# Semaphore wait targets split into a per-trip factor and a constant, with waits on one semaphore merged

A Trainium2 kernel in raw Bass, reviewed for correctness before it was run.

## The reference

~~~python
import numpy as np
import jax
import jax.numpy as jnp
def _softmax(x, axis=-1):
    return jax.nn.softmax(x, axis=axis)
def _gelu(x):
    return jax.nn.gelu(x, approximate=True)
def _silu(x):
    return jax.nn.silu(x)
def _sigmoid(x):
    return jax.nn.sigmoid(x)
def _layernorm(x, axis=-1, eps=1e-05):
    m = jnp.mean(x, axis=axis, keepdims=True)
    v = jnp.var(x, axis=axis, keepdims=True)
    return (x - m) / jnp.sqrt(v + eps)
def _scatter_add(tgt, idx, src, axis=0):
    return tgt.at[idx].add(src)
def _segment_sum(src, seg, n):
    return jax.ops.segment_sum(src, seg, n)
kernel_name = 'mk_flamingo_gated_d1_seqx_r4_8274e6'
def setup_inputs(seed: int=0):
    np.random.seed(seed)
    _w = jnp.asarray
    def _rec_inputs():
        import jax
        import jax.numpy as jnp
        _rk = jax.random.key(seed)
        x = 7.22e-05 + 1 * jax.random.normal(jax.random.fold_in(_rk, 1), (32, 256, 256), jnp.float32)
        _lenS = 256 - jax.random.randint(jax.random.fold_in(_rk, 7), (32,), 0, max(1, 256 // 4) + 1, jnp.int32)
        _lenS2 = 256 - jax.random.randint(jax.random.fold_in(_rk, 8), (32,), 0, max(1, 256 // 4) + 1, jnp.int32)
        _ctx_1024P = jax.random.normal(jax.random.fold_in(_rk, 11), (32, 16, 256), jnp.float32)
        _ctx_1024c = jax.random.dirichlet(jax.random.fold_in(_rk, 511), 0.3 * jnp.ones((16,), jnp.float32), (32, 256))
        _ctx_1024t = jnp.einsum('bsk,bkd->bsd', _ctx_1024c, _ctx_1024P)
        _ctx_1024t = _ctx_1024t * jax.lax.rsqrt(jnp.mean(jnp.square(_ctx_1024t)) + 1e-12) * 0.953939
        ctx_1024 = 4.13588e-05 + 0.999923 * (_ctx_1024t + 0.3 * jax.random.normal(jax.random.fold_in(_rk, 611), (32, 256, 256), jnp.float32))
        _g = jax.random.normal(jax.random.fold_in(_rk, 9001), (2, 1), jnp.float32)
        _g = jnp.sign(_g) * jnp.maximum(jnp.abs(_g), 1.0) + (_g == 0) * 1.0
        g_xattn = _g[0]
        g_ffn = _g[1]
        return (x, ctx_1024, g_xattn, g_ffn)
    x, ctx_1024, g_xattn, g_ffn = _rec_inputs()
    def _L0_xattn_setup():
        import jax, jax.numpy as jnp
        import numpy as np
        D_MODEL = 256
        NUM_HEADS = 16
        KERNEL_EPS = 0.0001
        NORM_STAB = 1e-06
        def _performer_forward(query, key, value, random_features):
            B, L, dm = query.shape
            h = NUM_HEADS
            d = dm // h
            m = random_features.shape[1]
            def split_heads(x):
                return x.reshape(B, L, h, d).transpose(0, 2, 1, 3)
            q, k, v = (split_heads(query), split_heads(key), split_heads(value))
            scale = dm ** (-0.25)
            q = q * scale
            k = k * scale
            proj_q = jnp.einsum('bhld,dm->bhlm', q, random_features)
            proj_k = jnp.einsum('bhld,dm->bhlm', k, random_features)
            h_q = -0.5 * jnp.sum(q * q, axis=-1, keepdims=True)
            h_k = -0.5 * jnp.sum(k * k, axis=-1, keepdims=True)
            q_stab = h_q
            k_stab = jnp.max(h_k)
            q_kernel = jnp.exp(h_q + (proj_q - q_stab))
            k_kernel = jnp.exp(h_k + (proj_k - k_stab))
            nc = m ** (-0.5)
            q_prime = nc * (q_kernel + KERNEL_EPS)
            k_prime = nc * (k_kernel + KERNEL_EPS)
            qp = q_prime.transpose(2, 0, 1, 3)
            kp = k_prime.transpose(2, 0, 1, 3)
            vp = v.transpose(2, 0, 1, 3)
            def step(carry, inp):
                S, Z = carry
                qt, kt, vt = inp
                S = S + kt[..., :, None] * vt[..., None, :]
                Z = Z + kt
                num = jnp.einsum('bhm,bhmd->bhd', qt, S)
                den = jnp.einsum('bhm,bhm->bh', qt, Z)
                return ((S, Z), (num, den))
            S0 = jnp.zeros((B, h, m, d), q_prime.dtype)
            Z0 = jnp.zeros((B, h, m), q_prime.dtype)
            _, (nums, dens) = jax.lax.scan(step, (S0, Z0), (qp, kp, vp))
            nums = nums.transpose(1, 2, 0, 3)
            dens = dens.transpose(1, 2, 0)[..., None]
            extreme = (jnp.abs(dens) <= NORM_STAB).astype(dens.dtype)
            dens = dens + 2.0 * NORM_STAB * extreme
            out = nums / dens
            return out.transpose(0, 2, 1, 3).reshape(B, L, dm)
        key = jax.random.key(seed)
        k1, k2, k3, k4 = jax.random.split(key, 4)
        B, L = (4, 512)
        d_head, m = (D_MODEL // NUM_HEADS, 64)
        return {'query': jax.random.normal(k1, (B, L, D_MODEL), jnp.float32), 'key': jax.random.normal(k2, (B, L, D_MODEL), jnp.float32), 'value': jax.random.normal(k3, (B, L, D_MODEL), jnp.float32), 'random_features': jax.random.normal(k4, (d_head, m), jnp.float32)}
    _L0_xattn_all = _L0_xattn_setup()
    _L0_xattn_in = {k: v for k, v in _L0_xattn_all.items() if k in ('random_features',)}
    del _L0_xattn_all
    def _L0_ffn_setup():
        import jax, jax.numpy as jnp
        import numpy as np
        D = 256
        H = 16
        HD = D // H
        L = 64
        E = 8
        B, T = (4, 512)
        EPS = 1e-06
        def _glorot(k, shape):
            fan_in, fan_out = (shape[-2], shape[-1])
            lim = np.sqrt(6.0 / (fan_in + fan_out)).astype(np.float32)
            return jax.random.uniform(k, shape, jnp.float32, -lim, lim)
        def _rmsnorm(x, gamma):
            return gamma * x * jax.lax.rsqrt(jnp.mean(x * x, axis=-1, keepdims=True) + EPS)
        key = jax.random.key(seed)
        ks = jax.random.split(key, 8)
        return {'x': jax.random.normal(ks[0], (B, T, D), jnp.float32), 'gamma1': jnp.ones((D,), jnp.float32), 'Wq': _glorot(ks[1], (D, D)), 'bq': jnp.zeros((D,), jnp.float32), 'Wdown': _glorot(ks[2], (D, L)), 'bdown': jnp.zeros((L,), jnp.float32), 'Wup': _glorot(ks[3], (L, 2 * D)), 'bup': jnp.zeros((2 * D,), jnp.float32), 'Wo': _glorot(ks[4], (D, D)), 'bo': jnp.zeros((D,), jnp.float32), 'gamma2': jnp.ones((D,), jnp.float32), 'Wg': _glorot(ks[5], (D, E)), 'bg': jnp.zeros((E,), jnp.float32), 'We': _glorot(ks[6], (E, D, D))}
    _L0_ffn_all = _L0_ffn_setup()
    _L0_ffn_in = {k: v for k, v in _L0_ffn_all.items() if k in ('gamma1', 'Wq', 'bq', 'Wdown', 'bdown', 'Wup', 'bup', 'Wo', 'bo', 'gamma2', 'Wg', 'bg', 'We')}
    del _L0_ffn_all
    return {'x': x, 'ctx_1024': ctx_1024, 'g_xattn': g_xattn, 'g_ffn': g_ffn, 'L0_xattn_random_features': _L0_xattn_in['random_features'], 'L0_ffn_gamma1': _L0_ffn_in['gamma1'], 'L0_ffn_Wq': _L0_ffn_in['Wq'], 'L0_ffn_bq': _L0_ffn_in['bq'], 'L0_ffn_Wdown': _L0_ffn_in['Wdown'], 'L0_ffn_bdown': _L0_ffn_in['bdown'], 'L0_ffn_Wup': _L0_ffn_in['Wup'], 'L0_ffn_bup': _L0_ffn_in['bup'], 'L0_ffn_Wo': _L0_ffn_in['Wo'], 'L0_ffn_bo': _L0_ffn_in['bo'], 'L0_ffn_gamma2': _L0_ffn_in['gamma2'], 'L0_ffn_Wg': _L0_ffn_in['Wg'], 'L0_ffn_bg': _L0_ffn_in['bg'], 'L0_ffn_We': _L0_ffn_in['We']}
def reference(x, ctx_1024, g_xattn, g_ffn, L0_xattn_random_features, L0_ffn_gamma1, L0_ffn_Wq, L0_ffn_bq, L0_ffn_Wdown, L0_ffn_bdown, L0_ffn_Wup, L0_ffn_bup, L0_ffn_Wo, L0_ffn_bo, L0_ffn_gamma2, L0_ffn_Wg, L0_ffn_bg, L0_ffn_We):
    import jax
    import jax.numpy as jnp
    def _L0_xattn_ref(query, key, value, random_features):
        import jax, jax.numpy as jnp
        import numpy as np
        D_MODEL = 256
        NUM_HEADS = 16
        KERNEL_EPS = 0.0001
        NORM_STAB = 1e-06
        def _performer_forward(query, key, value, random_features):
            B, L, dm = query.shape
            h = NUM_HEADS
            d = dm // h
            m = random_features.shape[1]
            def split_heads(x):
                return x.reshape(B, L, h, d).transpose(0, 2, 1, 3)
            q, k, v = (split_heads(query), split_heads(key), split_heads(value))
            scale = dm ** (-0.25)
            q = q * scale
            k = k * scale
            proj_q = jnp.einsum('bhld,dm->bhlm', q, random_features)
            proj_k = jnp.einsum('bhld,dm->bhlm', k, random_features)
            h_q = -0.5 * jnp.sum(q * q, axis=-1, keepdims=True)
            h_k = -0.5 * jnp.sum(k * k, axis=-1, keepdims=True)
            q_stab = h_q
            k_stab = jnp.max(h_k)
            q_kernel = jnp.exp(h_q + (proj_q - q_stab))
            k_kernel = jnp.exp(h_k + (proj_k - k_stab))
            nc = m ** (-0.5)
            q_prime = nc * (q_kernel + KERNEL_EPS)
            k_prime = nc * (k_kernel + KERNEL_EPS)
            qp = q_prime.transpose(2, 0, 1, 3)
            kp = k_prime.transpose(2, 0, 1, 3)
            vp = v.transpose(2, 0, 1, 3)
            def step(carry, inp):
                S, Z = carry
                qt, kt, vt = inp
                S = S + kt[..., :, None] * vt[..., None, :]
                Z = Z + kt
                num = jnp.einsum('bhm,bhmd->bhd', qt, S)
                den = jnp.einsum('bhm,bhm->bh', qt, Z)
                return ((S, Z), (num, den))
            S0 = jnp.zeros((B, h, m, d), q_prime.dtype)
            Z0 = jnp.zeros((B, h, m), q_prime.dtype)
            _, (nums, dens) = jax.lax.scan(step, (S0, Z0), (qp, kp, vp))
            nums = nums.transpose(1, 2, 0, 3)
            dens = dens.transpose(1, 2, 0)[..., None]
            extreme = (jnp.abs(dens) <= NORM_STAB).astype(dens.dtype)
            dens = dens + 2.0 * NORM_STAB * extreme
            out = nums / dens
            return out.transpose(0, 2, 1, 3).reshape(B, L, dm)
        return _performer_forward(query, key, value, random_features)
    def _L0_ffn_ref(x, gamma1, Wq, bq, Wdown, bdown, Wup, bup, Wo, bo, gamma2, Wg, bg, We):
        import jax, jax.numpy as jnp
        import numpy as np
        D = 256
        H = 16
        HD = D // H
        L = 64
        E = 8
        B, T = (4, 512)
        EPS = 1e-06
        def _glorot(k, shape):
            fan_in, fan_out = (shape[-2], shape[-1])
            lim = np.sqrt(6.0 / (fan_in + fan_out)).astype(np.float32)
            return jax.random.uniform(k, shape, jnp.float32, -lim, lim)
        def _rmsnorm(x, gamma):
            return gamma * x * jax.lax.rsqrt(jnp.mean(x * x, axis=-1, keepdims=True) + EPS)
        b, t = (x.shape[0], x.shape[1])
        h = _rmsnorm(x, gamma1)
        q = (h @ Wq + bq).reshape(b, t, H, HD)
        kv = ((h @ Wdown + bdown) @ Wup + bup).reshape(b, t, H, 2 * HD)
        k, v = jnp.split(kv, 2, axis=-1)
        att = jnp.einsum('bthd,btgd->bthg', q, k) / np.sqrt(HD).astype(np.float32)
        att = jax.nn.softmax(att, axis=-1)
        out = jnp.einsum('bthg,btgd->bthd', att, v).reshape(b, t, D)
        x = x + (out @ Wo + bo)
        h2 = _rmsnorm(x, gamma2)
        gate = jax.nn.softmax(h2 @ Wg + bg, axis=-1)
        combined = jnp.einsum('btd,edf,bte->btf', h2, We, gate)
        return x + combined
    x = x + jnp.tanh(g_xattn[0]) * _L0_xattn_ref(_layernorm(x, axis=-1), ctx_1024, ctx_1024, L0_xattn_random_features)
    x = x + jnp.tanh(g_ffn[0]) * _L0_ffn_ref(_layernorm(x, axis=-1), L0_ffn_gamma1, L0_ffn_Wq, L0_ffn_bq, L0_ffn_Wdown, L0_ffn_bdown, L0_ffn_Wup, L0_ffn_bup, L0_ffn_Wo, L0_ffn_bo, L0_ffn_gamma2, L0_ffn_Wg, L0_ffn_bg, L0_ffn_We)
    return x
_drawn_inputs = setup_inputs
def setup_inputs(seed=0):
    import zlib
    import numpy as np
    out = dict(_drawn_inputs(seed))
    spreads = {'L0_ffn_gamma1': (1.0, 0.2),
     'L0_ffn_bq': (0.0, 0.341),
     'L0_ffn_bdown': (0.0, 0.322),
     'L0_ffn_bup': (0.0, 0.1),
     'L0_ffn_bo': (0.0, 0.1),
     'L0_ffn_gamma2': (1.0, 0.2),
     'L0_ffn_bg': (0.0, 0.1)}
    factors = {}
    for name, (base, spread) in spreads.items():
        noise = np.random.default_rng([zlib.crc32(name.encode()), seed]).standard_normal(out[name].shape)
        drawn = base * np.exp(spread * noise) if base else spread * noise
        out[name] = jnp.asarray(drawn.astype(out[name].dtype))
    for name, factor in factors.items():
        out[name] = (out[name] * factor).astype(out[name].dtype)
    return out
~~~

## The kernel before

This version passed the check below.

Parts that the change does not touch are left out, as marked.

~~~python
from contextlib import ExitStack
import concourse.bass as bass
from concourse import mybir
F32 = mybir.dt.float32
F32R = mybir.dt.float32r
ALU = mybir.AluOpType
ACT = mybir.ActivationFunctionType
AX = mybir.AxisListType
P = 128
NB, L, D = 32, 256, 256
T = L // P
C = D // P
H, HD = 16, 16
M = 64
PAIRS = H * M // P
QUADS = H // 4
E = 8
R = 64
KERNEL_EPS, NORM_STAB = 1e-4, 1e-6
LN_EPS, RMS_EPS = 1e-5, 1e-6
QK_SCALE = D ** -0.25
CH = 4
SEPARATE_WAIT = {("dve", "aggr"), ("pe", "small"), ("pool", "scalar"), ("sp", "")}
class Step:
    def __init__(self, name, eng, ns, waits, run, dma=False, kind=""):
        self.name, self.eng, self.ns, self.waits, self.run, self.dma = name, eng, ns, waits, run, dma
        self.kind = kind
class Batch:
    def __init__(self, i, k):
        self.i, self.k, self.par = i, k, k % 2
    def times(self, c, add=0):
        return self.i * (2 * c) + (self.k * c + add)
    def pair_no(self):
        return self.i + self.k // 2
    def before(self, n):
        return Batch(self.i, self.k - n)
    def is_before_first(self, n):
        return isinstance(self.i, int) and 2 * self.i + self.k - n < 0
class Stream:
    def __init__(self, key, steps, new_sem):
        self.key, self.steps = key, steps
        self.per_batch, self.place, self.sems = {}, {}, {}
        for s in steps:
            if s.dma:
                self.sems[s.name] = [new_sem(f"{key}_{s.name}_{p}") for p in range(2)]
                continue
            self.per_batch[s.eng] = self.per_batch.get(s.eng, 0) + 1
            self.place[s.name] = self.per_batch[s.eng]
            if s.eng not in self.sems:
                self.sems[s.eng] = new_sem(f"{key}_{s.eng}")
        self.by_name = {s.name: s for s in steps}
    def target(self, name, batch):
        s = self.by_name[name]
        if s.dma:
            return self.sems[name][batch.par], (batch.pair_no() + 1) * 16
        return self.sems[s.eng], batch.times(self.per_batch[s.eng], self.place[name])
    def emit(self, step, eng, batch, streams):
        waited = False
        for w in step.waits:
            name = w.rstrip("-")
            back = len(w) - len(name)
            key, name = name.split(".")
            at = batch if key in "PFA" else Batch(0, 0)
            if at.is_before_first(back):
                continue
            sem, value = streams[key].target(name, at.before(back))
            if waited and step.eng == "sp":
                eng.nop(nofuse=True)
            eng.wait_ge(sem, value)
            waited = waited or not isinstance(value, int)
        if waited and (step.eng, step.kind) in SEPARATE_WAIT:
            eng.nop(nofuse=True)
        last = step.run(eng, batch)
        if step.dma:
            last.then_inc(self.sems[step.name][batch.par], 16)
        else:
            last.then_inc(self.sems[step.eng], 1)
def merged(lists):
    free, done, order = {}, {}, []
    heads = [0] * len(lists)
    while any(h < len(l) for h, (_, l) in zip(heads, lists)):
        best = None
        for n, (key, l) in enumerate(lists):
            if heads[n] < len(l):
                s = l[heads[n]]
                start = max([free.get(s.eng, 0)] + [done.get(w, 0) for w in s.waits])
                if best is None or start < best[0]:
                    best = (start, n, key, s)
        start, n, key, s = best
        heads[n] += 1
        free[s.eng] = start + s.ns
        done[f"{key}.{s.name}"] = start + s.ns + 150
        order.append((key, s))
    return order
class Ring:
    def __init__(self, key, banks, readers):
        self.key, self.banks, self.readers, self.n = key, banks, readers, 0
        assert len(readers) % banks == 0
    def take(self, reader):
        n = self.n
        self.n += 1
        assert self.readers[n] == reader, (n, self.readers[n], reader)
        before = n - self.banks
        name = self.readers[before % len(self.readers)]
        return n % self.banks, f"{self.key}.{name}" + ("-" if before < 0 else "")
def build(nc, x_d, ctx_d, gx_d, gf_d, rf_d, g1_d, wq_d, bq_d, wdn_d, bdn_d, wup_d, bup_d,
          wo_d, bo_d, g2_d, wg_d, bg_d, we_d, out_d):
    ctx = ExitStack()
    with ctx:
        def sb(name, shape, dt=F32):
            return ctx.enter_context(nc.sbuf_tensor(name, shape, dt))
        def sem(name):
            return ctx.enter_context(nc.semaphore(name))
        ctx.enter_context(nc.allow_non_contiguous_dma(reason="a few small parameter vectors"))
        p_ps = ctx.enter_context(nc.psum_tensor("p_ps", [P, 3, 512], F32))
        n_ps = ctx.enter_context(nc.psum_tensor("n_ps", [P, 2, 512], F32))
        f_ps = ctx.enter_context(nc.psum_tensor("f_ps", [P, 3, 512], F32))
        ident = sb("ident", [P, P])
        causal = sb("causal", [P, P])
        sel_tok = sb("sel_tok", [P, 2])
        neg_half = sb("neg_half", [P, 4])
        wf_hi, wf_lo = sb("wf_hi", [P, 4, P], F32R), sb("wf_lo", [P, 4, P], F32R)
        h_sel = sb("h_sel", [R, PAIRS, P], F32R)
        wqkv_hi, wqkv_lo = sb("wqkv_hi", [P, C, 3 * D], F32R), sb("wqkv_lo", [P, C, 3 * D], F32R)
        wo_hi, wo_lo = sb("wo_hi", [P, C, D], F32R), sb("wo_lo", [P, C, D], F32R)
        wg_hi, wg_lo = sb("wg_hi", [P, C, P], F32R), sb("wg_lo", [P, C, P], F32R)
        we_hi, we_lo = sb("we_hi", [P, C, E * D], F32R), sb("we_lo", [P, C, E * D], F32R)
        b_qkv = sb("b_qkv", [P, 3 * D])
        b_o = sb("b_o", [P, D])
        b_g = sb("b_g", [P, E])
        tanh_x, tanh_f = sb("tanh_x", [P, 1]), sb("tanh_f", [P, 1])
        g_cols = sb("g_cols", [P, 2])
        hk = sb("hk", [P, NB * T, H])
        hk_min, hk_col, stab = sb("hk_min", [P, 1]), sb("hk_col", [P, 1]), sb("stab", [P, 1])
        streams = {}
        early = ExitStack()
        stage = early.enter_context(nc.sbuf_tensor("stage", [P, C * E * D], F32))
        c_chunk = [early.enter_context(nc.sbuf_tensor(f"c_chunk{p}", [P, CH * T, D], F32)) for p in range(2)]
        stage_q = early.enter_context(nc.sbuf_tensor("stage_q", [P, C, D], F32))
        stage_o = early.enter_context(nc.sbuf_tensor("stage_o", [P, C, D], F32))
        qkv32 = early.enter_context(nc.sbuf_tensor("qkv32", [P, C, 3 * D], F32))
        stage_o2 = early.enter_context(nc.sbuf_tensor("stage_o2", [P, 2 * D], F32))
        early.close()
        bn6f, mvf = sb("bn6f", [P, T, 6]), sb("mvf", [P, T, 2])
        var_f, r_f = sb("var_f", [P, 2, T]), sb("r_f", [P, 2, T])
        y, yb, hn = sb("y", [P, T, D]), sb("yb", [P, T, D]), sb("hn", [P, T, D])
        ht_hi, ht_lo = sb("ht_hi", [P, C, L], F32R), sb("ht_lo", [P, C, L], F32R)
        qkv = sb("qkv", [P, T, 3 * D])
        q_t, k_t, v_t = sb("q_t", [P, H, 32]), sb("k_t", [P, H, 32]), sb("v_t", [P, HD, 32])
        q_bd = sb("q_bd", [P, T, H, 32])
        s_max, s_sub = sb("s_max", [P, 32]), sb("s_sub", [P, 32, H])
        s_exp, s_sum, s_rec = sb("s_exp", [P, 32, H]), sb("s_sum", [P, 32]), sb("s_rec", [P, 32])
        p_bd, p_t = sb("p_bd", [P, 32, T, H]), sb("p_t", [P, 32, 32])
        o_tok = sb("o_tok", [P, T, D])
        ot_hi, ot_lo = sb("ot_hi", [P, C, L], F32R), sb("ot_lo", [P, C, L], F32R)
        y2 = sb("y2", [P, T, D])
        ms, r2 = sb("ms", [P, T]), sb("r2", [P, T])
        h2n = sb("h2n", [P, T, D])
        h2_hi, h2_lo = sb("h2_hi", [P, C, L], F32R), sb("h2_lo", [P, C, L], F32R)
        gl = sb("gl", [E, L])
        ga, gb, gate = sb("ga", [P, T, E]), sb("gb", [P, T, E]), sb("gate", [P, T, E])
        gm, gr = sb("gm", [P, T]), sb("gr", [P, T])
        acc = [[sb(f"acc{t}_{n}", [P, D]) for n in range(2)] for t in range(T)]
        outb = [sb(f"outb{n}", [P, T, D]) for n in range(2)]
        stage_d = sb("stage_d", [P, C, R])
        stage_u = sb("stage_u", [R, 2 * D])
        stage_g = sb("stage_g", [P, C, P])
        stage_f = sb("stage_f", [P, 4, P])
        wdn_t = sb("wdn_t", [R, C, P])
        bdn_col, bdn_wide = sb("bdn_col", [R, 1]), sb("bdn_wide", [R, P])
        gamma1, gamma2 = sb("gamma1", [P, C]), sb("gamma2", [P, C])
        W = []
        def w(name, eng, waits, run, dma=False):
            W.append(Step(name, eng, 100, waits, run, dma))
        def const_tri(e, b):
            return e.affine_select(out=causal[:, :], in_=causal[:, :], compare_op=ALU.is_ge, fill=0.0,
                                   base=0, pattern=[[1, P]], channel_multiplier=-1)
        w("zero_id", "pool", [], lambda e, b: e.memset(ident[:, :], 0.0))
        w("one_tri", "pool", [], lambda e, b: e.memset(causal[:, :], 1.0))
        w("zero_f", "dve", [], lambda e, b: e.memset(stage_f[:, :, :], 0.0))
        w("zero_g", "dve", [], lambda e, b: e.memset(stage_g[:, :, :], 0.0))
        w("half", "dve", [], lambda e, b: e.memset(neg_half[:, :], -0.5))
        w("ident", "pool", ["W.zero_id"], lambda e, b: e.affine_select(
            out=ident[:, :], in_=ident[:, :], compare_op=ALU.not_equal, fill=1.0, base=0,
            pattern=[[-1, P]], channel_multiplier=1))
        w("tri", "pool", ["W.one_tri"], const_tri)
        w("h_sel", "dve", ["W.ident"], lambda e, b: e.tensor_tensor(
            h_sel[:, :, :].rearrange("p a (e m) -> p (a e) m", m=M),
            ident[0:R, 0:H].unsqueeze(2).to_broadcast([R, H, M]),
            ident[0:R, 32:32 + H].unsqueeze(2).to_broadcast([R, H, M]), ALU.add))
        loads = [
            ("ld_gx", lambda: (g_cols[:, 0:1], gx_d.rearrange("(a n) -> a n", a=1).to_broadcast([P, 1]))),
            ("ld_gf", lambda: (g_cols[:, 1:2], gf_d.rearrange("(a n) -> a n", a=1).to_broadcast([P, 1]))),
            ("ld_g1", lambda: (gamma1[:, :], g1_d.rearrange("(c p) -> p c", p=P))),
            ("ld_g2", lambda: (gamma2[:, :], g2_d.rearrange("(c p) -> p c", p=P))),
            ("ld_q", lambda: (stage_q[:, :, :], wq_d.rearrange("(c p) n -> p c n", p=P))),
            ("ld_dn", lambda: (stage_d[:, :, :], wdn_d.rearrange("(c p) n -> p c n", p=P))),
            ("ld_bdn", lambda: (bdn_col[:, :], bdn_d.rearrange("(p a) -> p a", a=1))),
            ("ld_up", lambda: (stage_u[:, :], wup_d)),
            ("ld_bq", lambda: (b_qkv[:, 0:D], bq_d.rearrange("(a n) -> a n", a=1).to_broadcast([P, D]))),
            ("ld_bup", lambda: (b_qkv[:, D:3 * D], bup_d.rearrange("(a n) -> a n", a=1).to_broadcast([P, 2 * D]))),
            ("ld_o", lambda: (stage_o[:, :, :], wo_d.rearrange("(c p) n -> p c n", p=P))),
            ("ld_bo", lambda: (b_o[:, :], bo_d.rearrange("(a n) -> a n", a=1).to_broadcast([P, D]))),
            ("ld_bg", lambda: (b_g[:, :], bg_d.rearrange("(a n) -> a n", a=1).to_broadcast([P, E]))),
        ]
        for name, ops in loads:
            w(name, "act", [], lambda e, b, ops=ops: e.dma_start(*ops()), dma=True)
        w("ld_g", "act", ["W.zero_g"], lambda e, b: e.dma_start(
            stage_g[:, :, 0:E], wg_d.rearrange("(c p) n -> p c n", p=P)), dma=True)
        for c in range(C):
            w(f"ld_e{c}", "act", [], lambda e, b, c=c: e.dma_start(
                stage[:, c * E * D:(c + 1) * E * D].rearrange("p (e f) -> p e f", e=E),
                we_d[:, c * P:(c + 1) * P, :].rearrange("e p f -> p e f")), dma=True)
        for h in range(8):
            w(f"ld_f{h}", "act", ["W.zero_f"], lambda e, b, h=h: e.dma_start(
# ... lines 216 to 272 left out
        A = []
        A.append(Step("load", "sp", 100, ["A.square--"], lambda e, b: e.dma_start(
            c_chunk[b.par][:, :, :],
            ctx_d[bass.ds(b.times(CH), CH), :, :].rearrange("b (t p) d -> p (b t) d", p=P)), dma=True))
        A.append(Step("square", "act", 1900, ["A.load"], lambda e, b: e.activation(
            c_chunk[b.par][:, :, :], c_chunk[b.par][:, :, :], ACT.Square, scale=QK_SCALE)))
        A.append(Step("sum", "dve", 2200, ["A.square"], lambda e, b: e.tensor_reduce(
            hk[:, bass.ds(b.times(CH * T), CH * T), :],
            c_chunk[b.par][:, :, :].rearrange("p n (h d) -> p n h d", d=HD), AX.X, ALU.add)))
        A[0].waits = ["A.sum--"]
        S = []
        last_chunk = NB // CH - 1
        def s(name, eng, waits, run):
            S.append(Step(name, eng, 100, waits, run))
        s("min", "dve", ["A.end"], lambda e, b: e.tensor_reduce(
            hk_min[:, :], hk[:, :, :], AX.XY, ALU.min))
        s("col", "dve", ["S.min"], lambda e, b: e.tensor_scalar(
# ... lines 290 to 310 left out
        Pn = []
        def p(name, eng, ns, waits, run, dma=False, kind=""):
            Pn.append(Step(name, eng, ns, waits, run, dma, kind))
        p_ring = Ring("P", 3, ["h_t"] + [f"q_exp{n}" for n in range(4)] + [f"k_exp{n}" for n in range(4)]
                      + [f"a_{k}{q}" for q in range(QUADS) for k in ("diag0", "cross", "diag1")])
        def rows(dram, b):
            return dram[bass.ds(b.times(1), 1), :, :].rearrange("b (t p) d -> p (b t) d", p=P)
        p("x_load", "sp", 50, ["P.x1--"], lambda e, b: e.dma_start(x_in[b.par][:, :, :], rows(x_d, b)), True)
        p("c_load", "sp", 50, ["P.x1--"],
          lambda e, b: e.dma_start(c_in[b.par][:, :, :], rows(ctx_d, b)), True)
        p("bn", "dve", 700, ["P.x_load", "P.bn_agg-"], lambda e, b: [
            e.bn_stats(bn6[:, t, :], x_in[b.par][:, t, :]) for t in range(T)][-1])
        p("bn_agg", "dve", 150, ["P.bn", "P.xn-"], lambda e, b: [
            e.bn_aggr(mv[:, t, :], bn6[:, t, :]) for t in range(T)][-1], kind="aggr")
# ... lines 325 to 328 left out
        p("xn", "dve", 450, ["P.rstd", "P.x_t-"], lambda e, b: [
            e.tensor_scalar(xn[:, t, :], x_in[b.par][:, t, :], mv[:, t, 0:1], rstd[:, t:t + 1],
                            ALU.subtract, ALU.mult) for t in range(T)][-1])
        def turn(bank, src):
# ... lines 333 to 339 left out
        def h2_run(e, b):
            src = hk[:, bass.ds(b.times(T), T), :]
            return e.activation(h2[:, :, 0:H].bitcast(F32R), src, ACT.Copy)
        p("h_hi", "act", 250, ["S.zero_h2", "P.h_tr-", "P.h_lo-"], h2_run)
        p("h_lo", "dve", 120, ["P.h_hi"], lambda e, b: e.tensor_tensor(
            h2[:, :, 32:32 + H], hk[:, bass.ds(b.times(T), T), :], h2[:, :, 0:H], ALU.subtract))
        p("v1", "pool", 600, ["P.c_load", "P.av3-", "S.one_v1"], lambda e, b: e.tensor_copy(
            v1[:, :, :, 0:HD], c_in[b.par][:, :, :].rearrange("p t (h d) -> p t h d", d=HD)), kind="scalar")
        p("c_t", "pe", 500, ["P.c_load", "P.x1-", "W.ident"],
          turn(lambda c: n_ps[:, 1, c * L:(c + 1) * L], lambda b: c_in[b.par]))
        p("k_hi", "act", 620, ["P.c_t"], lambda e, b: e.activation(
            k_hi[:, :, :].rearrange("p a b -> p (a b)"), n_ps[:, 1, :], ACT.Copy))
# ... lines 352 to 366 left out
        def features(src_hi, src_lo, n, bank, with_h):
            def run(e, b):
                for half in range(2):
                    pr = 2 * n + half
                    c, r = divmod(pr, 4)
                    ps = p_ps[:, bank, half * L:(half + 1) * L]
                    e.matmul(ps, wf_hi[:, r, :], src_hi[:, c, :], start=True, stop=False)
                    e.matmul(ps, wf_lo[:, r, :], src_hi[:, c, :], start=False, stop=False)
                    last = e.matmul(ps, wf_hi[:, r, :], src_lo[:, c, :], start=False, stop=not with_h)
                    if with_h:
                        last = e.matmul(ps, h_sel[:, pr, :], h_t[:, :], start=False, stop=True)
                return last
            return run
        for key, hi, lo, dst in (("k", k_hi, k_lo, kf), ("q", q_hi, q_lo, qf)):
            pass
        order = [("q", q_hi, q_lo, qf), ("k", k_hi, k_lo, kf)]
        for key, hi, lo, dst in order:
            for n in range(4):
                bank, free = p_ring.take(f"{key}_exp{n}")
                waits = [f"P.{key}_lo", free] + (["P.h_t"] if key == "k" else [])
                p(f"{key}_mm{n}", "pe", 970 if key == "k" else 720, waits + ["W.wf_lo", "W.h_sel"],
                  features(hi, lo, n, bank, key == "k"))
                flat = dst[:, 2 * n:2 * n + 2, :].rearrange("p a b -> p (a b)")
                p(f"{key}_exp{n}", "act", 620, [f"P.{key}_mm{n}", "P.a_mm3-"],
                  lambda e, b, bank=bank, flat=flat: e.activation(flat, p_ps[:, bank, :], ACT.Exp))
                p(f"{key}f{n}", "pool", 600, [f"P.{key}_exp{n}"],
                  lambda e, b, flat=flat: e.tensor_scalar(flat, flat, KERNEL_EPS, 1.0, ALU.add, ALU.mult), kind="scalar")
        def head(q, j):
# ... lines 395 to 418 left out
        for q in range(QUADS):
# ... lines 420 to 424 left out
            p(f"a_mm{q}", "pe", 2750, frees + [f"P.qf{q | 1}", f"P.kf{q | 1}"], scores(q, banks))
            reader = f"P.av{q - 2}" if q >= 2 else f"P.av{q + 2}-"
            mask = causal[:, :].unsqueeze(1).to_broadcast([P, 4, P])
            def masked(q, bank, col):
# ... lines 429 to 457 left out
        p("x1", "dve", 620, ["P.o_x", "P.x_load", "F.out--"], lambda e, b: e.tensor_tensor(
            x1[b.par][:, :, :], o_x[:, :, :], x_in[b.par][:, :, :], ALU.add))
        s("zero_h2", "dve", [], lambda e, b: e.memset(h2[:, :, :], 0.0))
        s("zero_v1", "dve", [], lambda e, b: e.memset(v1[:, :, :, :], 0.0))
        s("one_v1", "dve", ["S.zero_v1"], lambda e, b: e.memset(v1[:, :, :, HD:HD + 1], 1.0))
        Fn = []
        def f(name, eng, ns, waits, run, dma=False, kind=""):
            Fn.append(Step(name, eng, ns, waits, run, dma, kind))
        f_ring = Ring("F", 3, ["ht_lo0", "ht_lo1", "qk0", "qk1", "vv", "s_sub", "o_tok", "ot_lo", "y2",
                               "h2_lo0", "h2_lo1", "gl", "ga"]
                      + [f"e{t}_{n}b" for t in range(T) for n in range(4)])
        f("bn", "dve", 700, ["P.x1", "F.bn_agg-"], lambda e, b: [
            e.bn_stats(bn6f[:, t, :], x1[b.par][:, t, :]) for t in range(T)][-1])
        f("bn_agg", "dve", 150, ["F.bn", "F.hn-"], lambda e, b: [
            e.bn_aggr(mvf[:, t, :], bn6f[:, t, :]) for t in range(T)][-1], kind="aggr")
# ... lines 473 to 479 left out
        def norm(dst, which):
            return lambda e, b: [e.tensor_scalar(
                dst[:, t, :], x1[b.par][:, t, :], mvf[:, t, 0:1], r_f[:, which, t:t + 1],
                ALU.subtract, ALU.mult) for t in range(T)][-1]
        f("hn", "dve", 450, ["F.rstd", "F.h_t1-"], norm(hn, 1))
# ... lines 485 to 499 left out
        def three_passes(e, out, a_hi, a_lo, b_hi, b_lo):
            for c in range(C):
                e.matmul(out, a_hi(c), b_hi(c), start=(c == 0), stop=False)
                e.matmul(out, a_hi(c), b_lo(c), start=False, stop=False)
                last = e.matmul(out, a_lo(c), b_hi(c), start=False, stop=(c == C - 1))
            return last
        def tok(tile, t):
# ... lines 507 to 539 left out
            return last
        f("s_mm", "pe", 8700, ["F.q_bd", "F.k_t", free], s_mm, kind="small")
        f("v_t", "dve", 620, ["F.vv", "F.pv-"], lambda e, b: e.transpose(
            v_t[:, :, :], qkv[:, :, 2 * D:3 * D].rearrange("p t (g d) -> p d t g", d=HD)))
        sc = f_ps[:, bank, :].rearrange("p (n g) -> p n g", g=H)
        def per_row(tile):
            return tile[:, :].unsqueeze(2).to_broadcast([P, 32, H])
        f("s_max", "dve", 620, ["F.s_mm", "F.s_sub-"], lambda e, b: e.tensor_reduce(
            s_max[:, :], sc, AX.X, ALU.max))
        f("s_sub", "dve", 620, ["F.s_max", "F.s_exp-"], lambda e, b: e.tensor_tensor(
            s_sub[:, :, :], sc, per_row(s_max), ALU.subtract))
        f("s_exp", "act", 620, ["F.s_sub", "F.s_norm-"], lambda e, b: e.activation(
            s_exp[:, :, :], s_sub[:, :, :], ACT.Exp, scale=float(HD) ** -0.5))
        f("s_sum", "dve", 620, ["F.s_exp"], lambda e, b: e.tensor_reduce(
            s_sum[:, :], s_exp[:, :, :], AX.X, ALU.add))
        f("s_rec", "dve", 90, ["F.s_sum"], lambda e, b: e.reciprocal(s_rec[:, :], s_sum[:, :]))
        f("s_norm", "dve", 620, ["F.s_rec"], lambda e, b: e.tensor_tensor(
            s_exp[:, :, :], s_exp[:, :, :], per_row(s_rec), ALU.mult))
        f("p_bd", "dve", 650, ["F.s_norm"], lambda e, b: [e.tensor_scalar(
            p_bd[:, :, t, :], s_exp[:, :, :], sel_tok[:, t:t + 1], None, ALU.mult) for t in range(T)][-1])
        f("p_t", "dve", 1150, ["F.p_bd", "F.pv-"], lambda e, b: e.transpose(
            p_t[:, :, :], p_bd[:, :, :, :].rearrange("p n t g -> p n (t g)")))
        bank, free = f_ring.take("o_tok")
        def pv(e, b, bank=bank):
            for n in range(32):
                for j in range(4):
                    r = slice(32 * j, 32 * j + 32)
                    last = e.matmul(f_ps[r, bank, n * HD:(n + 1) * HD], p_t[r, n, :], v_t[r, :, n],
                                    start=True, stop=True, tile_position=(32 * j, 32 * j))
            return last
        f("pv", "pe", 8700, ["F.p_t", "F.v_t", free], pv, kind="small")
        f("o_tok", "dve", 620, ["F.pv", "F.o_tr-"], lambda e, b, bank=bank: e.transpose(
            o_tok[:, :, :].rearrange("p t (h d) -> p d t h", d=HD),
            f_ps[:, bank, :].rearrange("p (n d) -> p d n", d=HD)))
        bank, free = f_ring.take("ot_lo")
        f("o_tr", "pe", 500, ["F.o_tok", free], lambda e, b, bank=bank: [
            e.transpose(f_ps[:, bank, c * L + t * P:c * L + (t + 1) * P], o_tok[:, t, c * P:(c + 1) * P],
                        ident[:, :]) for c in range(C) for t in range(T)][-1])
        f("ot_hi", "act", 620, ["F.o_tr"], lambda e, b, bank=bank: e.activation(
            ot_hi[:, :, :].rearrange("p a b -> p (a b)"), f_ps[:, bank, :], ACT.Copy))
        f("ot_lo", "dve", 620, ["F.ot_hi"], lambda e, b, bank=bank: e.tensor_tensor(
            ot_lo[:, :, :].rearrange("p a b -> p (a b)"), f_ps[:, bank, :],
            ot_hi[:, :, :].rearrange("p a b -> p (a b)").bitcast(F32), ALU.subtract))
        bank, free = f_ring.take("y2")
        def o_mm(e, b, bank=bank):
            for t in range(T):
                last = three_passes(e, f_ps[:, bank, t * D:(t + 1) * D], tok(ot_hi, t), tok(ot_lo, t),
                                    cols(wo_hi, 0, D), cols(wo_lo, 0, D))
            return last
        f("o_mm", "pe", 1440, ["F.ot_lo", free, "W.wo_lo"], o_mm)
        f("y2", "dve", 620, ["F.o_mm", "F.yb", "F.e0_0a-", "F.e1_0a-", "F.h2n-"], lambda e, b, bank=bank:
          e.tensor_tensor(y2[:, :, :], f_ps[:, bank, :].rearrange("p (t n) -> p t n", t=T),
                          yb[:, :, :], ALU.add))
        f("bn2", "dve", 700, ["F.y2", "F.hn"], lambda e, b: [
            e.bn_stats(bn6f[:, t, :], y2[:, t, :]) for t in range(T)][-1])
        f("bn2_agg", "dve", 150, ["F.bn2", "F.y"], lambda e, b: [
            e.bn_aggr(mvf[:, t, :], bn6f[:, t, :]) for t in range(T)][-1], kind="aggr")
        f("ms0", "dve", 70, ["F.bn2_agg", "F.ms-"], lambda e, b: e.tensor_tensor(
            ms[:, :], mvf[:, :, 0], mvf[:, :, 0], ALU.mult))
        f("ms1", "dve", 70, ["F.ms0", "F.r2-"], lambda e, b: e.tensor_tensor(
            gm[:, :], ms[:, :], mvf[:, :, 1], ALU.add))
        f("ms", "dve", 70, ["F.ms1"], lambda e, b: e.tensor_scalar(
            ms[:, :], gm[:, :], RMS_EPS, None, ALU.add))
        f("r2", "pool", 300, ["F.ms", "F.h2n-"], lambda e, b: e.tensor_tensor(
            r2[:, :], ms[:, :], neg_half[:, 0:T], ALU.pow))
        f("h2n", "dve", 450, ["F.r2", "F.h2_t1-"], lambda e, b: [e.tensor_scalar(
            h2n[:, t, :], y2[:, t, :], r2[:, t:t + 1], None, ALU.mult) for t in range(T)][-1])
        turn_c("h2_t", h2n, ["F.h2n"], h2_hi, h2_lo, "h2_lo")
        bank, free = f_ring.take("gl")
        f("g_mm", "pe", 730, ["F.h2_lo1", free, "W.wg_lo"], lambda e, b, bank=bank: three_passes(
            e, f_ps[:, bank, 0:L], lambda c: wg_hi[:, c, :], lambda c: wg_lo[:, c, :],
            lambda c: h2_hi[:, c, :], lambda c: h2_lo[:, c, :]))
        f("gl", "act", 420, ["F.g_mm", "F.g_t-"], lambda e, b, bank=bank: e.activation(
            gl[:, :], f_ps[0:E, bank, 0:L], ACT.Copy))
        gbank, gfree = f_ring.take("ga")
        def g_steps():
            bank, free = gbank, gfree
            f("g_t", "pe", 150, ["F.gl", free], lambda e, b, bank=bank: [
                e.transpose(f_ps[:, bank, t * E:(t + 1) * E], gl[:, t * P:(t + 1) * P], ident[0:E, 0:E])
                for t in range(T)][-1], kind="small")
            f("ga", "dve", 90, ["F.g_t", "F.gb-", "W.ld_bg"], lambda e, b, bank=bank: e.tensor_tensor(
                ga[:, :, :], f_ps[:, bank, 0:T * E].rearrange("p (t e) -> p t e", t=T),
                b_g[:, :].unsqueeze(1).to_broadcast([P, T, E]), ALU.add))
            f("gmax", "dve", 90, ["F.ga", "F.ms"], lambda e, b: e.tensor_reduce(gm[:, :], ga[:, :, :], AX.X, ALU.max))
            f("gb", "dve", 90, ["F.gmax", "F.gexp-"], lambda e, b: e.tensor_tensor(
                gb[:, :, :], ga[:, :, :], gm[:, :].unsqueeze(2).to_broadcast([P, T, E]), ALU.subtract))
            f("gexp", "act", 250, ["F.gb", "F.e1_3b-"], lambda e, b: e.activation(
                gate[:, :, :], gb[:, :, :], ACT.Exp))
            f("gsum", "dve", 90, ["F.gexp"], lambda e, b: e.tensor_reduce(gm[:, :], gate[:, :, :], AX.X, ALU.add))
            f("grec", "dve", 90, ["F.gsum"], lambda e, b: e.reciprocal(gr[:, :], gm[:, :]))
            f("gate", "dve", 90, ["F.grec"], lambda e, b: e.tensor_tensor(
                gate[:, :, :], gate[:, :, :], gr[:, :].unsqueeze(2).to_broadcast([P, T, E]), ALU.mult))
        g_steps()
        for t in range(T):
            for n in range(4):
                bank, free = f_ring.take(f"e{t}_{n}b")
                f(f"e_mm{t}_{n}", "pe", 1370, ["F.h2_lo1", free, "W.we_lo"], lambda e, b, t=t, n=n, bank=bank:
                  three_passes(e, f_ps[:, bank, :], tok(h2_hi, t), tok(h2_lo, t),
                               cols(we_hi, 2 * n * D, 2 * (n + 1) * D), cols(we_lo, 2 * n * D, 2 * (n + 1) * D)))
                for half in range(2):
                    ex = 2 * n + half
                    src = y2[:, t, :] if ex == 0 else acc[t][(ex - 1) % 2][:, :]
                    before = "F.gate" if ex == 0 else f"F.e{t}_{(ex - 1) // 2}{'ab'[(ex - 1) % 2]}"
                    waits = [f"F.e_mm{t}_{n}", before] + (["F.out-"] if ex == 1 else [])
                    f(f"e{t}_{n}{'ab'[half]}", "dve", 350, waits, lambda e, b, t=t, ex=ex, half=half, bank=bank, src=src:
                      e.scalar_tensor_tensor(out=acc[t][ex % 2][:, :], in0=f_ps[:, bank, half * D:(half + 1) * D],
                                             scalar=gate[:, t, ex:ex + 1], in1=src, op0=ALU.mult, op1=ALU.add))
        f("out", "dve", 700, ["F.e0_3b", "F.e1_3b", "F.store--", "W.tanh"], lambda e, b: [
            e.scalar_tensor_tensor(out=outb[b.par][:, t, :], in0=acc[t][1][:, :], scalar=tanh_f[:, 0:1],
                                   in1=x1[b.par][:, t, :], op0=ALU.mult, op1=ALU.add) for t in range(T)][-1])
        f("store", "sp", 50, ["F.out"], lambda e, b: e.dma_start(
            out_d[bass.ds(b.times(1), 1), :, :].rearrange("b (t p) d -> p (b t) d", p=P),
            outb[b.par][:, :, :]), True)
        for key, steps in (("W", W), ("A", A), ("S", S), ("P", Pn), ("F", Fn)):
            streams[key] = Stream(key, steps, sem)
        names = {"pe": "tensor", "act": "scalar", "dve": "vector", "pool": "gpsimd", "sp": "sync"}
        both = merged([("P", Pn), ("F", Fn)])
        def emit(eng_key, eng, key, steps, batch):
            for st in steps:
                if st.eng == eng_key:
                    streams[key].emit(st, eng, batch, streams)
        def first(st):
            return st.dma or st.eng == "pool" or st.name.startswith("zero")
        def program(eng_key, eng):
            emit(eng_key, eng, "W", [st for st in W if first(st)], Batch(0, 0))
            for k in range(2):
                emit(eng_key, eng, "A", A, Batch(0, k))
            if eng_key in ("sp", "act", "dve"):
                with eng.Fori(1, NB // CH // 2) as i:
                    for k in range(2):
                        emit(eng_key, eng, "A", A, Batch(i, k))
            emit(eng_key, eng, "W", [st for st in W if not first(st)], Batch(0, 0))
            emit(eng_key, eng, "S", S, Batch(0, 0))
            def beside(i, k):
                for key, st in both:
                    if st.eng == eng_key:
                        streams[key].emit(st, eng, Batch(i, k) if key == "P" else Batch(i, k - 1), streams)
            emit(eng_key, eng, "P", Pn, Batch(0, 0))
            beside(0, 1)
            with eng.Fori(0, (NB - 2) // 2) as i:
                beside(i, 2)
                beside(i, 3)
            emit(eng_key, eng, "F", Fn, Batch((NB - 2) // 2, 1))
            if eng_key == "sp":
                for par in range(2):
                    eng.wait_ge(*streams["F"].target("store", Batch((NB - 2) // 2, par)))
        streams["A"].place["end"] = streams["A"].place["sum"]
        end_steps = Step("end", "dve", 0, [], None)
        streams["A"].by_name["end"] = end_steps
        plain = streams["A"].target
        streams["A"].target = lambda name, batch: plain(
            "sum", Batch(0, last_chunk)) if name == "end" else plain(name, batch)
        block = ctx.enter_context(nc.Block())
        @block.sync
        def _(eng):
            program("sp", eng)
        @block.gpsimd
        def _(eng):
            program("pool", eng)
        @block.scalar
        def _(eng):
            program("act", eng)
        @block.vector
        def _(eng):
            program("dve", eng)
        @block.tensor
        def _(eng):
            program("pe", eng)
_INS = ['x', 'ctx_1024', 'g_xattn', 'g_ffn', 'L0_xattn_random_features', 'L0_ffn_gamma1', 'L0_ffn_Wq',
        'L0_ffn_bq', 'L0_ffn_Wdown', 'L0_ffn_bdown', 'L0_ffn_Wup', 'L0_ffn_bup', 'L0_ffn_Wo', 'L0_ffn_bo',
        'L0_ffn_gamma2', 'L0_ffn_Wg', 'L0_ffn_bg', 'L0_ffn_We']
def kernel(**inputs):
    import numpy as _np
    import concourse.bacc as _bacc
    from concourse import mybir as _mybir
    from concourse.bass_utils import run_bass_kernel_spmd as _run
    nc = _bacc.Bacc("TRN2", target_bir_lowering=False, num_devices=1)
    arrays, args = {}, []
    for name in _INS:
        a = _np.ascontiguousarray(inputs[name])
        arrays[f"in_{name}"] = a
        args.append(nc.dram_tensor(f"in_{name}", a.shape, _mybir.dt.from_np(a.dtype), kind="ExternalInput").ap())
    args.append(nc.dram_tensor("out_0", (NB, L, D), F32, kind="ExternalOutput").ap())
    build(nc, *args)
    r = _run(nc, [arrays], core_ids=[0])
    return r.results[0]["out_0"]
~~~

## The change

A step often waits on several producers that count on the same semaphore, and only the highest count matters. The change makes `target` return the semaphore, its increase per loop trip and a constant, so two waits on one semaphore can be compared while the kernel is built. `emit` then keeps the larger constant per semaphore and issues one `wait_ge`. The aim is fewer wait instructions and fewer register computations in the steady loop, with the same ordering.

~~~diff
--- before.py
+++ after.py
@@ -29,10 +29,8 @@
     def __init__(self, i, k):
         self.i, self.k, self.par = i, k, k % 2
     def times(self, c, add=0):
         return self.i * (2 * c) + (self.k * c + add)
-    def pair_no(self):
-        return self.i + self.k // 2
     def before(self, n):
         return Batch(self.i, self.k - n)
     def is_before_first(self, n):
         return isinstance(self.i, int) and 2 * self.i + self.k - n < 0
@@ -51,24 +49,29 @@
         self.by_name = {s.name: s for s in steps}
     def target(self, name, batch):
         s = self.by_name[name]
         if s.dma:
-            return self.sems[name][batch.par], (batch.pair_no() + 1) * 16
-        return self.sems[s.eng], batch.times(self.per_batch[s.eng], self.place[name])
+            return self.sems[name][batch.par], 16, (batch.k // 2 + 1) * 16
+        c = self.per_batch[s.eng]
+        return self.sems[s.eng], 2 * c, batch.k * c + self.place[name]
     def emit(self, step, eng, batch, streams):
-        waited = False
+        needed = {}
         for w in step.waits:
             name = w.rstrip("-")
             back = len(w) - len(name)
             key, name = name.split(".")
             at = batch if key in "PFA" else Batch(0, 0)
             if at.is_before_first(back):
                 continue
-            sem, value = streams[key].target(name, at.before(back))
+            sem, per_i, value = streams[key].target(name, at.before(back))
+            if sem.name not in needed or needed[sem.name][2] < value:
+                needed[sem.name] = (sem, per_i, value)
+        waited = False
+        for sem, per_i, value in needed.values():
             if waited and step.eng == "sp":
                 eng.nop(nofuse=True)
-            eng.wait_ge(sem, value)
-            waited = waited or not isinstance(value, int)
+            eng.wait_ge(sem, batch.i * per_i + value if per_i else value)
+            waited = waited or bool(per_i) and not isinstance(batch.i, int)
         if waited and (step.eng, step.kind) in SEPARATE_WAIT:
             eng.nop(nofuse=True)
         last = step.run(eng, batch)
         if step.dma:
@@ -681,15 +684,20 @@
                 beside(i, 3)
             emit(eng_key, eng, "F", Fn, Batch((NB - 2) // 2, 1))
             if eng_key == "sp":
                 for par in range(2):
-                    eng.wait_ge(*streams["F"].target("store", Batch((NB - 2) // 2, par)))
+                    st_sem, per_i, value = streams["F"].target("store", Batch(0, par))
+                    eng.wait_ge(st_sem, (NB - 2) // 2 * per_i + value)
         streams["A"].place["end"] = streams["A"].place["sum"]
         end_steps = Step("end", "dve", 0, [], None)
         streams["A"].by_name["end"] = end_steps
         plain = streams["A"].target
-        streams["A"].target = lambda name, batch: plain(
-            "sum", Batch(0, last_chunk)) if name == "end" else plain(name, batch)
+        def a_target(name, batch):
+            if name != "end":
+                return plain(name, batch)
+            sem_, _, value = plain("sum", Batch(0, last_chunk))
+            return sem_, 0, value
+        streams["A"].target = a_target
         block = ctx.enter_context(nc.Block())
         @block.sync
         def _(eng):
             program("sp", eng)
~~~

## The check

The check is the build for the chip, then a run in the instruction-level simulator with its race detector on. The run must end, and the outputs must be finite and agree with the reference within bounds. The ways it can end:

A. it passes
B. a data race: two accesses to the same memory (SBUF, PSUM or DRAM) that nothing orders, a PSUM bank conflict among them
C. a semaphore race: a wait that different increments can meet, or an increment or clear that is not ordered with a wait and can change what the wait sees
D. deadlock or hang: instructions wait on each other for ever, whether the build finds the cycle, the simulator stops, or the run times out
E. NaN or inf turns up in an output or on the way
F. wrong values: finite, but they differ from the reference by more than the check allows
G. a read of memory that was never written or still holds another tile's data, or an access out of bounds
H. the build refuses the kernel: no space, an operand or instruction that the hardware rules do not allow, or a check of the builder such as low-precision accumulation
I. the chip stops the program with an error

## The review, before the run

The arithmetic, buffers, PSUM rings and step lists are unchanged. Only the emitted waits differ, so the question is whether each new wait equals the old one or a stronger one that can still be met.

**P, F and A waits.** The old compute target was `batch.times(c, place)`, that is i·2c + k·c + place. The new one returns `2 * c` and `batch.k * c + self.place[name]`, and `emit` forms `batch.i * per_i + value`. `before(n)` changes only `k`, so `i` is the same for waiter and target, and the values are equal. The DMA target was (i + k//2 + 1)·16 and is now i·16 + (k//2 + 1)·16, also equal. With k = -1 it gives i·16 on parity 1, as before.

**Merging.** Entries under one `sem.name` come from one stream and one engine, or one DMA parity, so they share `per_i`. Keeping the larger constant implies the smaller wait. No P/F/A ordering edge is lost, so no new data race is seen.

**A.end.** `a_target` returns factor 0 and the constant for the last chunk. It is used by S at `Batch(0, 0)`, and the value is right.

**Final store wait.** (NB-2)//2 = 15, so each parity waits for 15·16 + 16 = 256. Each parity stores 16 batches, which gives 256. This is right.

**W and S waits from inside P and F.** This place deserves the least trust. `emit` still chooses `at = batch if key in "PFA" else Batch(0, 0)`, because W and S run once. Formerly the target used that `Batch(0, 0)` throughout, and the result was the plain integer `place`. Now `target` returns `2 * c` for W and S as well, and the trip number no longer comes from `at`. The line `eng.wait_ge(sem, batch.i * per_i + value if per_i else value)` uses the waiting step's own `batch.i`. Only `A.end` gets a factor of 0; W and S do not.

Take `p("c_t", "pe", 500, ["P.c_load", "P.x1-", "W.ident"], ...)`. `ident` is the third pool step in W, after `zero_id` and `one_tri`, and `tri` is a fourth, so c ≥ 4. W is emitted once per engine, so the W pool semaphore ends at c.
- Prologue and `beside(0, 1)`: i = 0, wait for 3, met.
- Loop trip i = 0: wait for 3, met.
- Loop trip i = 1: wait for 2c + 3, at least 11 when c = 4. The semaphore stops at c, whatever c is, so this wait can never be met.

The same happens elsewhere:
- `v1` on pool waits on `S.one_v1`, and `h_hi` on ACT waits on `S.zero_h2`. Each asks for 2c + place in trip 1 of a semaphore that stops at its own c.
- The feature matmuls wait on `W.wf_lo` and `W.h_sel`.
- `ga` waits on the DMA `W.ld_bg`, which is incremented once to 16. Trip 1 asks for 32.
- `o_mm`, `g_mm`, `e_mm` and `out` wait on `W.wo_lo`, `W.wg_lo`, `W.we_lo` and `W.tanh`.
- The drain `Batch(15, 1)` would ask for 30c + place.

Nothing increments W or S semaphores again. In trip 1 PE, pool and ACT stop at such waits. DVE then starves on their results, and SP starves on `P.x1--` and `F.out`. The final store wait for 256 is never reached. Trip 0 runs normally, so the program builds and makes progress before it freezes.

**Other suspicions.** W and S waits in the loop are now register expressions. The precedence of `... if per_i else value` is as intended. Loop A uses only A waits with the right `i`, so it finishes. W and S themselves run at i = 0. A missing `sem.name` attribute or register exhaustion would stop the build; both seem unlikely. Values up to the stall match the previous version, so no NaN, unwritten read or wrong number should appear first.

Chances: A 2%, B 1%, C 2%, D 91%, E 0.5%, F 0.5%, G 0.5%, H 2%, I 0.5%.

Forecast: D

## The result

The version deadlocked.

~~~text
DeadlockException: Deadlock detected!
simulate(): machine quiescent with 14 timeline(s) still parked — deadlock:
  core 0 I-117: parked on SemWait { wait: SyncWait { sync_type: semaphore, id: 166, ant_name: Some("F_dve"), wait_mode: sem_ge_reg, wait_value: None, wait_reg: Some("SP_tmp_114") }, receive_overhead_ns: 0 }
  core 0 I-235: parked on SemWait { wait: SyncWait { sync_type: semaphore, id: 101, ant_name: Some("W_dve"), wait_mode: sem_ge_reg, wait_value: None, wait_reg: Some("Pool_tmp_232") }, receive_overhead_ns: 35 }
  core 0 I-2995: parked on DeviceAcquire { device: Engine { engine: PE, component: WAIT_STAGE }, role: OTHER, parts: DeviceParts { mask: 65535, mode: 0 } }
  core 0 I-2995: parked on SemWait { wait: SyncWait { sync_type: semaphore, id: 100, ant_name: Some("W_pool"), wait_mode: sem_ge_reg, wait_value: None, wait_reg: Some("PE_tmp_2992") }, receive_overhead_ns: 29 }
  core 0 I-2996: parked on DeviceAcquire { device: Engine { engine: PE, component: WAIT_STAGE }, role: OTHER, parts: DeviceParts { mask: 65535, mode: 0 } }
  core 0 I-2997: parked on DeviceAcquire { device: Engine { engine: PE, component: WAIT_STAGE }, role: OTHER, parts: DeviceParts { mask: 65535, mode: 0 } }
  core 0 I-2998: parked on DeviceAcquire { device: Engine { engine: PE, component: WAIT_STAGE }, role: OTHER, parts: DeviceParts { mask: 65535, mode: 0 } }
  core 0 I-3000: parked on DeviceAcquire { device: Engine { engine: PE, component: WAIT_STAGE }, role: OTHER, parts: DeviceParts { mask: 65535, mode: 0 } }
  core 0 I-4802: parked on DeviceAcquire { device: Engine { engine: Pool, component: WAIT_STAGE }, role: OTHER, parts: DeviceParts { mask: 65535, mode: 0 } }
  core 0 I-4808: parked on SemWait { wait: SyncWait { sync_type: semaphore, id: 156, ant_name: Some("S_dve"), wait_mode: sem_ge_reg, wait_value: None, wait_reg: Some("Activation_tmp_531") }, receive_overhead_ns: 4 }
  core 0 I-4821: parked on SemWait { wait: SyncWait { sync_type: semaphore, id: 163, ant_name: Some("P_pool"), wait_mode: sem_ge_reg, wait_value: None, wait_reg: Some("DVE_tmp_1217") }, receive_overhead_ns: 11 }
  The program has branches, so an instruction said to be still to come may never run.
  Core 0: PE is stuck at I-2995 (Matmult, kernel.py:339): W_pool (Sem100) is 4 and must be >= 11. Everything found on this core that adds to it has run; PL I-159 (TensorScalarAffineSelect, kernel.py:179) is the last in program order.
[cut]
~~~

## The repair

A later version passed the same check. Against the failing version:

~~~diff
--- before.py
+++ after.py
@@ -57,18 +57,19 @@
         needed = {}
         for w in step.waits:
             name = w.rstrip("-")
             back = len(w) - len(name)
             key, name = name.split(".")
             at = batch if key in "PFA" else Batch(0, 0)
             if at.is_before_first(back):
                 continue
             sem, per_i, value = streams[key].target(name, at.before(back))
+            per_i = per_i if key in "PFA" else 0
             if sem.name not in needed or needed[sem.name][2] < value:
                 needed[sem.name] = (sem, per_i, value)
         waited = False
         for sem, per_i, value in needed.values():
             if waited and step.eng == "sp":
                 eng.nop(nofuse=True)
             eng.wait_ge(sem, batch.i * per_i + value if per_i else value)
             waited = waited or bool(per_i) and not isinstance(batch.i, int)
         if waited and (step.eng, step.kind) in SEPARATE_WAIT:
@@ -80,19 +81,19 @@
             last.then_inc(self.sems[step.eng], 1)
 def merged(lists):
     free, done, order = {}, {}, []
     heads = [0] * len(lists)
     while any(h < len(l) for h, (_, l) in zip(heads, lists)):
         best = None
         for n, (key, l) in enumerate(lists):
             if heads[n] < len(l):
                 s = l[heads[n]]
-                start = max([free.get(s.eng, 0)] + [done.get(w, 0) for w in s.waits])
+                start = max([free.get(s.eng, 0)] + [done.get(w, 0) for w in s.waits if w[0] == key])
                 if best is None or start < best[0]:
                     best = (start, n, key, s)
         start, n, key, s = best
         heads[n] += 1
         free[s.eng] = start + s.ns
         done[f"{key}.{s.name}"] = start + s.ns + 150
         order.append((key, s))
     return order
 class Ring:
~~~

## Which parts matter

Each of these was run through the same check:

- only the part of the repair at lines 66 to 66 (from `if sem.name not in needed or needed[sem.name][2] < value:`) of the failing version: passed the check
- only the part of the repair at lines 89 to 89 (from `start = max([free.get(s.eng, 0)] + [done.get(w, 0) for w in s.waits])`) of the failing version: deadlocked, as before

## Why

**The fault.** `emit` chooses a batch for each wait with `at = batch if key in "PFA" else Batch(0, 0)`. Streams W and S run once, so a wait on them must refer to batch 0 however far the waiting step has got.

Before the change `target` received that batch and folded its trip number into the value. For `Batch(0, 0)` the result was the plain place of the step, or 16 for a DMA.

After the change `target` returns a factor and a constant: `return self.sems[s.eng], 2 * c, batch.k * c + self.place[name]`. The constant still comes from `at`. The factor is multiplied later by another batch's trip number, in `eng.wait_ge(sem, batch.i * per_i + value if per_i else value)`, where `batch` is the waiting step's own. For P, F and A the two trip numbers agree, because `before` changes only `k`. For W and S they agree only while the waiter's `i` is 0. `a_target` gives factor 0 to `A.end` alone.

**The arithmetic of the message.** The pool steps of W are `zero_id`, `one_tri`, `ident` and `tri`, so c = 4 and `ident` has place 3. A wait on `W.ident` becomes 8·i + 3. In the prologue, in `beside(0, 1)` and in the loop's trip i = 0 it asks for 3 and is met. In trip i = 1 it asks for 11. The tool says `W_pool (Sem100) is 4 and must be >= 11`, which is this wait in that trip.

**Who waits for whom.** In code order, every pool step of W is emitted by the first line of `program`, long before the loop. PE's wait stands inside the loop. The tool agrees that everything adding to the semaphore has run and that an affine select was last. There is no cycle here; PE waits for a count that no remaining instruction can supply.

Pool is parked on `W_dve` and ACT on `S_dve`, both against a register. The increments of those semaphores also lie wholly before the loop, in the W and S emits of DVE's program. The ACT wait fits `h_hi`, which waits on `S.zero_h2`. DVE is parked on `P_pool`, which Pool raises from its own P steps, and Pool is stopped. SP is parked on `F_dve`, which DVE raises. These two are followers.

**The repair.** The line `per_i = per_i if key in "PFA" else 0`, placed before the merge, removes the fault. W and S waits become constants again: place for an engine step, 16 for a DMA. That is the old condition, so it is a cure and not a silencing. The merging of waits stays and is sound. Run alone, this part passed.

The other part, `if w[0] == key` in `merged`, changes only the modelled start times that order P and F steps. Run alone, it deadlocked as before, so it does not remove the fault.

**Not settled.** The part of the message printed here gives numbers only for PE. The register values of the other parked waits are not printed. The step at kernel.py:339 cannot be named with certainty, because the body of `turn` and nearby steps are left out; `c_t` is one visible step that waits on `W.ident`. The step behind Pool's wait on `W_dve` is likewise not visible.

## On a chip

Yes: the waits are real instructions asking for counts that nothing in the program produces, so the kernel would hang on a chip as well. This rests on the code and on the Trainium skill's "Debugging Trainium Hangs", which lists unsatisfiable semaphore waits among the causes of a hang; no chip run is shown.

## The review in hindsight

The review was right, in both the letter and the cause. The step that decided it was to ask which trip number multiplies the new factor for a stream that runs once: "The line `eng.wait_ge(sem, batch.i * per_i + value if per_i else value)` uses the waiting step's own `batch.i`."

It then counted the pool steps of W, took `ident` as place 3 and obtained 2c + 3, "at least 11 when c = 4". The tool printed exactly 4 and 11. It also checked that trip i = 0 passes, which explains why the program runs for a while before it stops.

The places it listed for the other engines agree only in part with the tool. ACT on `S_dve` fits its `h_hi`. Pool was parked on `W_dve`, not on the `S.one_v1` wait that it named for `v1`. The visible lines show no Pool step in the loop that waits on a DVE step of W, so this could not be read from them, and it does not affect the forecast.

## What to carry to other kernels

When a semaphore target is split into a per-trip factor and a constant, check that the trip number applied later belongs to the same batch as the one from which the constant was built. Treat producers that run once apart: their semaphores stop growing, so their waits must not contain the loop variable. Evaluate each kind of wait at trip 0 and again at trip 1, against the final count of its semaphore, because trip 0 hides this fault.
